# A change to a kernel

A Trainium2 kernel in raw Bass. Each change is traced through the code before it is run; then its result is given, and at the end why.

## The inputs

From the reference program:

~~~python
kernel_name = 'mk_gnn_ffn_d4_gnn_r16_0d3869'
~~~

The reference program's inputs, by name, type and shape:

~~~text
x: float32 [625, 768]
src: int32 [10625]
dst: int32 [10625]
L0_gnn_W: float32 [64, 64]
L0_gnn_attn_l: float32 [1, 12, 64]
L0_gnn_attn_r: float32 [1, 12, 64]
L0_gnn_W_res: float32 [64, 64]
L0_ffn_router_w: float32 [8, 768]
L0_ffn_w1: float32 [8, 768, 192]
L0_ffn_w2: float32 [8, 192, 768]
L1_gnn_W: float32 [768, 768]
L1_gnn_b: float32 [768]
L1_ffn_norm1_w: float32 [768]
L1_ffn_norm1_b: float32 [768]
L1_ffn_qkv_w: float32 [2304, 768]
L1_ffn_qkv_b: float32 [2304]
L1_ffn_proj_w: float32 [768, 768]
L1_ffn_proj_b: float32 [768]
L1_ffn_norm2_w: float32 [768]
L1_ffn_norm2_b: float32 [768]
L1_ffn_w_gate: float32 [768, 8]
L1_ffn_W1: float32 [8, 768, 192]
L1_ffn_b1: float32 [8, 192]
L1_ffn_W2: float32 [8, 192, 768]
L1_ffn_b2: float32 [8, 768]
L2_gnn_W1: float32 [768, 768]
L2_gnn_b1: float32 [768]
L2_gnn_W2: float32 [768, 768]
L2_gnn_b2: float32 [768]
L2_ffn_phi: float32 [4, 1024, 768]
L2_ffn_w1: float32 [4, 768, 192]
L2_ffn_b1: float32 [4, 192]
L2_ffn_w2: float32 [4, 192, 768]
L2_ffn_b2: float32 [4, 768]
L3_gnn_W1: float32 [768, 2048]
L3_gnn_a1_src: float32 [4, 512]
L3_gnn_a1_dst: float32 [4, 512]
L3_gnn_b1: float32 [2048]
L3_gnn_W2: float32 [2048, 768]
L3_gnn_a2_src: float32 [1, 768]
L3_gnn_a2_dst: float32 [1, 768]
L3_gnn_b2: float32 [768]
L3_ffn_router_w: float32 [8, 768]
L3_ffn_up_w: float32 [8, 768, 192]
L3_ffn_down_w: float32 [8, 192, 768]
~~~

## The kernel

This version passes the check below. Parts that the changes do not touch are left out, as marked.

~~~python
from contextlib import ExitStack, contextmanager
import concourse.bass as bass
from concourse import mybir
F32 = mybir.dt.float32
F16 = mybir.dt.float16
BF16 = mybir.dt.bfloat16
I32 = mybir.dt.int32
U32 = mybir.dt.uint32
ALU = mybir.AluOpType
ACT = mybir.ActivationFunctionType
AX = mybir.AxisListType
P = 128
N = 625
T = 125
NT = N // T
D = 768
KD = D // P
# ... lines 18 to 27 left out
        self.eng, self.sem, self.n, self.base = eng, sem, 0, 0
# ... lines 29 to 38 left out
        before = self.base + self.n
# ... lines 40 to 43 left out
        self.base, self.n = before + count * per, 0
class Kit:
    def __init__(self, nc, ctx):
        self.nc, self.ctx, self.stage_no = nc, ctx, 0
    def sb(self, mem, name, shape, dt=F32):
        self.stage_no += 1
        return mem.enter_context(self.nc.sbuf_tensor(f"{name}_{self.stage_no}", shape, dt))
# ... lines 51 to 59 left out
    def bank(self, i):
        return self.ps[:, i * 512:(i + 1) * 512]
def cols(t):
    return slice(t * T, (t + 1) * T)
def row_of(vec, parts, n=None):
    return vec.rearrange("(a n) -> a n", a=1).to_broadcast([parts, vec.shape[0]])
def setup(k, x, src, dst):
# ... lines 67 to 71 left out
    with ExitStack() as mem, k.sems(
# ... lines 73 to 82 left out
        def main(s):
            return k.bank(s)[0:T, 0:512]
        def rest(s):
            return k.bank(5)[0:T, s * REST:(s + 1) * REST] if s < 4 else k.bank(6)[0:T, 0:REST]
# ... lines 87 to 103 left out
        def _(dve):
# ... lines 105 to 112 left out
            with dve.Fori(0, EC // G) as i:
                dve.wait_ge(onehot_used, i + 1)
                for g in range(G):
                    for side in range(2):
                        dve.tensor_scalar(oh[:, g, side, 0:N], ioh[0:T, :], ef[:, side, bass.ds(i * G + g, 1)],
# ... lines 118 to 127 left out
        def _(pe):
            pe.wait_ge(cleared, 1)
            for b in range(7):
                pe.matmul(k.bank(b)[0:T, :], zero[:, 0:T], zero[:], start=True, stop=False, skip_group_check=True)
            with pe.Fori(0, EC // G) as i:
                for g in range(G):
                    pe.wait_ge(onehot_ready, i * (2 * G) + (2 * g + 2))
                    for s in range(NT):
                        for out, a, b in ((main(s), 0, 512), (rest(s), 512, N)):
                            last = pe.matmul(out, oh[:, g, 0, cols(s)], oh[:, g, 1, a:b], start=False, stop=False,
                                             skip_group_check=True)
                last.then_inc(onehot_used, 1)
            pe.matmul(k.bank(6)[0:T, :], zero[:, 0:T], zero[:], start=False, stop=True,
# ... lines 141 to 144 left out
            for d in range(NT):
                if d >= 3:
                    pe.wait_ge(mask_done, d - 2)
                for s in range(NT):
                    last = pe.transpose(k.slot(d % 3)[0:T, TR + s * T:TR + (s + 1) * T], k.C[:, s, cols(d)],
# ... lines 150 to 240 left out
def add_loops(k):
    nc = k.nc
    with ExitStack() as mem, k.sems("own_dve looped deg_ready inverted rooted") as (
            own_dve, looped, deg_ready, inverted, rooted), nc.Block() as block:
        inv = k.sb(mem, "inverse_degree", [T, NT])
        off = k.sb(mem, "off_diagonal", [T, T])
        @block.vector
        def _(dve):
            own = Own(dve, own_dve)
            own.link(dve.tensor_scalar(off[:], k.ident[0:T, 0:T], -1.0, 1.0, ALU.mult, ALU.add))
            for s in range(NT):
                dve.tensor_tensor(k.C[:, s, cols(s)], k.C[:, s, cols(s)], k.ident[0:T, 0:T], ALU.add
                                  ).then_inc(looped, 1)
                own.sign(dve.tensor_tensor(k.MASK[:, s, cols(s)], k.MASK[:, s, cols(s)], off[:], ALU.mult))
            dve.wait_ge(deg_ready, 1)
            dve.reciprocal(inv[:], k.bank(7)[0:T, 0:NT]).then_inc(inverted, 1)
        @block.scalar
        def _(act):
            act.wait_ge(inverted, 1)
            act.activation(k.dinv[:], inv[:], ACT.Sqrt).then_inc(rooted, 1)
        @block.tensor
        def _(pe):
            pe.wait_ge(looped, NT)
            for d in range(NT):
                for s in range(NT):
                    last = pe.matmul(k.bank(7)[0:T, d:d + 1], k.C[:, s, cols(d)], k.ones[0:T, 0:1],
# ... lines 267 to 309 left out
def gat_weights_parts(k, E, rows, r_dram, H, A12, B1, rows_loaded, e_ready, e_free, p_ready, p_free, own_sem, PB):
# ... lines 311 to 313 left out
    def act_head(act, h, b, round_no, nth):
        act.wait_ge(rows_loaded[b], round_no)
        for s in range(NT):
            e = E[(b * NT + s) % 2]
            act.wait_ge(e_free, nth + (s + 1))
            act.activation(e[:, 0, :], rows[b][:, 0, :], ACT.Exp, bias=A12[:, s, bass.ds(h, 1)]).then_inc(e_ready, 1)
            act.activation(e[:, 1, :], rows[b][:, 1, :], ACT.Exp, bias=B1[:, s, bass.ds(h, 1)]).then_inc(e_ready, 1)
# ... lines 321 to 330 left out
def l0_gnn(k, W, al, ar, Wr):
    nc, H, HD = k.nc, 12, 64
    a1_dram, r_dram = k.dram("l0_a", [2 * H, N]), k.dram("l0_r", [2 * H, N])
    with ExitStack() as mem:
        FTX = k.sb(mem, "ft", [T, NT, H, HD + 1])
# ... lines 336 to 338 left out
        with ExitStack() as tmp, k.sems(
# ... lines 340 to 347 left out
            def _(pool):
                pool.memset(Wbd[:], 0.0).then_inc(cleared, 1)
                pool.memset(FTX[:, :, :, HD:HD + 1], 1.0).then_inc(cleared, 1)
            @block.sync
            def _(sp):
# ... lines 353 to 355 left out
                for n, w in enumerate((W, Wr)):
                    for b in range(2):
                        sp.dma_start(Wbd[b * HD:(b + 1) * HD, n, b * HD:(b + 1) * HD], w).then_inc(loaded, 16)
                sp_part(sp)
            @block.tensor
            def _(pe):
                pe.wait_ge(loaded, 64)
                for t in range(NT):
                    if t >= 3:
                        pe.wait_ge(ft_moved, t - 2)
                    for c in range(KD):
                        last = pe.matmul(k.bank(2 * (t % 3) + c // 3)[0:T, (c % 3) * P:(c % 3 + 1) * P],
                                         k.XT[:, c, cols(t)], Wbd[:, 0, :], start=True, stop=True)
# ... lines 369 to 371 left out
            def _(act):
                for t in range(NT):
                    act.wait_ge(product_done, t + 1)
                    out = FTX[:, t, :, 0:HD].rearrange("p (b h) e -> p b h e", b=2)
                    pv = k.slot(t % 3)[0:T].rearrange("p (b n) -> p b n", b=2)[:, :, 0:384]
                    for b in range(2):
                        ins = act.activation(out[:, b], pv[:, b].rearrange("p (h e) -> p h e", e=HD), ACT.Copy)
                    ins.then_inc(ft_moved, 1)
            @block.vector
            def _(dve):
                own = Own(dve, own_dve)
                dve.wait_ge(attn_loaded, 32)
                for t in range(NT):
                    dve.wait_ge(ft_moved, t + 1)
                    for n in range(2):
                        own.link(dve.tensor_tensor(prod[:, n, :].rearrange("p (h e) -> p h e", e=HD),
                                                   FTX[:, t, :, 0:HD],
                                                   attn[:, n, :].rearrange("p (h e) -> p h e", e=HD), ALU.mult))
                        dve.tensor_reduce(A12[:, t, n * H:(n + 1) * H],
                                          prod[:, n, :].rearrange("p (h e) -> p h e", e=HD), AX.X,
# ... lines 392 to 394 left out
        with ExitStack() as tmp, k.sems(
# ... lines 396 to 420 left out
            def _(dve):
# ... lines 422 to 426 left out
                def normalise(h, b):
                    dve.wait_ge(agg_done, h + 1)
                    o = k.bank(b)[0:T, 0:NT * (HD + 1)].rearrange("p (t e) -> p t e", e=HD + 1)
                    own.link(dve.tensor_scalar(den[:], o[:, :, HD:HD + 1], 1e-16, None, ALU.max))
                    own.link(dve.reciprocal(den[:], den[:]))
                    own.link(dve.tensor_tensor(agg[:, :, bass.ds(h * HD, HD)], o[:, :, 0:HD],
                                               den[:].to_broadcast([T, NT, HD]), ALU.mult))
# ... lines 434 to 452 left out
            def _(pe):
                pe.sem_inc(p_free, 2)
                with pe.Fori(0, H // 2) as i:
                    for b in range(2):
                        pe.wait_ge(p_ready, i * (2 * NT) + (b + 1) * NT)
                        pe.wait_ge(agg_free, i * 2 + (b + 1))
                        for d in range(NT):
                            for s in range(NT):
                                last = pe.matmul(k.bank(b)[0:T, d * (HD + 1):(d + 1) * (HD + 1)],
                                                 PB[b][:, s, cols(d)], FTX[:, s, bass.ds(i * 2 + b, 1), :],
# ... lines 463 to 466 left out
                for t in range(NT):
                    if t >= 3:
                        pe.wait_ge(res_used, t - 2)
                    for c in range(KD):
                        last = pe.matmul(k.bank(2 + 2 * (t % 3) + c // 3)[0:T, (c % 3) * P:(c % 3 + 1) * P],
                                         k.XT[:, c, cols(t)], Wbd[:, 1, :], start=True, stop=True)
                    last.then_inc(res_done, 1)
def product(pe, out, pairs):
    for n, (lhsT, rhs) in enumerate(pairs):
        last = pe.matmul(out, lhsT, rhs, start=(n == 0), stop=(n == len(pairs) - 1), skip_group_check=True)
    return last
def wide(pe, slot, parts, pairs):
    for a, n in HALVES:
        last = product(pe, slot[0:parts, MM + a:MM + a + n], pairs(a, n))
# ... lines 481 to 485 left out
def gcn_aggregate(k, src, scale_out):
    def pe_tile(pe, slot, d):
        for b in range(2):
            last = product(pe, slot[0:T, b * 512:b * 512 + 384],
                           [(k.C[:, s, cols(d)], src[:, s, b * 384:(b + 1) * 384]) for s in range(NT)])
        return last
    return pe_tile
def load_weight(sp, buf, w, sem):
    sp.dma_start(buf, w.rearrange("(k p) n -> p k n", p=P)).then_inc(sem, 16)
# ... lines 495 to 506 left out
def l1_gnn(k, W, bias):
    nc = k.nc
    with ExitStack() as mem, k.sems(
# ... lines 510 to 520 left out
        def _(pe):
            pe.wait_ge(w_loaded, 16)
            for t in range(NT):
                if t >= 4:
                    pe.wait_ge(h_ready, t - 3)
                for b in range(2):
                    last = product(pe, k.slot(t % 4)[0:T, b * 512:b * 512 + 384],
                                   [(k.XT[:, c, cols(t)], w[:, c, b * 384:(b + 1) * 384]) for c in range(KD)])
# ... lines 529 to 553 left out
def l2_gnn(k, W1, b1, W2, b2):
    nc = k.nc
    dinv_dram = k.dram("dinv_row", [1, N])
    with ExitStack() as mem, k.sems(
# ... lines 558 to 585 left out
        def _(pe):
# ... lines 587 to 590 left out
            for conv in range(2):
# ... lines 592 to 595 left out
                for t in range(NT):
                    if t >= 3:
                        pe.wait_ge(h_ready, conv * NT + t - 2)
                    for b in range(2):
                        last = product(pe, k.slot(t % 3)[0:T, b * 512:b * 512 + 384],
                                       [(src[:, c, cols(t)], w[:, c, b * 384:(b + 1) * 384]) for c in range(KD)])
# ... lines 602 to 642 left out
def moe(k, router, w1, w2, acted, gating, b1=None, b2=None):
# ... lines 644 to 646 left out
    PAIRC = 2 * F // P
    gates_dram = k.dram("gates", [NE, NP])
    with ExitStack() as mem, k.sems(
# ... lines 650 to 684 left out
        def _(sp):
            sp.dma_start(rw[:], router.rearrange("(k p) e -> p k e", p=P)).then_inc(r_loaded, 16)
            def load_pair(pair, b):
                for e in range(2):
                    sp.dma_start(w1b[b][:, :, e * F:(e + 1) * F], w1v[pair * 2 + e]).then_inc(w1_loaded[b], 16)
            def load_gates(pair, b):
                sp.dma_start(g2[b][:], gates_dram[bass.ds(pair * 2, 2), :]).then_inc(g_loaded[b], 16)
# ... lines 692 to 703 left out
            for pair in range(2, 4):
                sp.wait_ge(up_done, (pair - 1) * PAIRC)
                sp.wait_ge(gate_done, (pair - 1) * PAIRC)
                load_pair(pair, pair % 2)
                load_gates(pair, pair % 2)
        @block.tensor
        def _(pe):
            pe.wait_ge(r_loaded, 16)
            for t in range(NT):
                last = product(pe, k.bank(7)[0:T, t * NE:(t + 1) * NE],
                               [(k.XT[:, c, cols(t)], rw[:, c, :]) for c in range(KD)])
            last.then_inc(logits_done, 1)
            pe.wait_ge(sel_ready, 1)
            def up(chunk):
                pair, b, c = chunk // PAIRC, (chunk // PAIRC) % 2, chunk % PAIRC
                if c == 0:
                    pe.wait_ge(w1_loaded[b], 32 * (pair // 2 + 1))
# ... lines 721 to 724 left out
            def spread(chunk):
                pair, b, c = chunk // PAIRC, (chunk // PAIRC) % 2, chunk % PAIRC
# ... lines 727 to 733 left out
                if c == 0:
                    pe.wait_ge(g_loaded[b], 16 * (pair // 2 + 1))
# ... lines 736 to 748 left out
            for t in range(NT):
                if t >= 3:
                    pe.wait_ge(down_used, t - 2)
                for b in range(2):
                    pairs = [(HT[:, c, cols(t)], w2b[:, c, b * 384:(b + 1) * 384]) for c in range(NC)]
                    if b1 is not None:
                        pairs.append((gT[:, cols(t)], b2s[:, b * 384:(b + 1) * 384]))
                    last = product(pe, k.slot(t % 3)[0:T, b * 512:b * 512 + 384], pairs)
# ... lines 757 to 772 left out
        def _(dve):
# ... lines 774 to 777 left out
            own.link(dve.tensor_copy(lg[:], k.bank(7)[0:T, 0:NT * NE].rearrange("p (t e) -> p t e", e=NE)))
# ... lines 779 to 826 left out
def at(sem_wait, sem, base, const):
    if isinstance(base, int):
        if base + const > 0:
            sem_wait(sem, base + const)
    else:
        assert const > 0
        sem_wait(sem, base + const)
# ... lines 834 to 841 left out
            for t in range(NT):
                last = pe.transpose(k.slot(c % 4)[:, TR + t * T:TR + (t + 1) * T], src[:, t, c * P:(c + 1) * P],
                                    k.ident[0:T, 0:T])
            last.then_inc(turned, 1)
    def dve_part(dve):
        for c in range(KD):
            dve.wait_ge(turned, c + 1)
            dve.tensor_copy(out[:, c, 0:3 * T], k.slot(c % 4)[:, TR:TR + 3 * T]).then_inc(moved_dve, 1)
    def act_part(act):
        for c in range(KD):
            act.wait_ge(turned, c + 1)
            act.activation(out[:, c, 3 * T:N], k.slot(c % 4)[:, TR + 3 * T:TR + N], ACT.Copy).then_inc(moved_act, 1)
    return pe_part, dve_part, act_part
def attention(k, x, qkv_w, qkv_b, qkv_columns, proj_w, proj_b):
    nc, H, HD = k.nc, 12, 64
    SCALE = HD ** -0.5
    GC = 3
    NG = 2 * KD // GC
    with ExitStack() as mem:
        QK = k.sb(mem, "qk", [P, 2 * KD, N])
        V = k.sb(mem, "v", [T, NT, D])
        O = k.sb(mem, "o", [T, NT, D])
        with ExitStack() as tmp, k.sems(
                "w_loaded0 w_loaded1 v_loaded b_loaded qk_done qk_moved v_done v_moved") as (
                w_loaded0, w_loaded1, v_loaded, b_loaded, qk_done, qk_moved, v_done, v_moved), nc.Block() as block:
            w_loaded = [w_loaded0, w_loaded1]
            wg = [k.sb(tmp, "qk_weights", [P, KD, GC * P]) for _ in range(2)]
            wv = k.sb(tmp, "v_weights", [P, KD, D])
            bc = k.sb(tmp, "qkv_bias", [P, 3 * KD])
            vrow = k.sb(tmp, "v_bias", [T, D])
            wsrc = qkv_w.rearrange("(k p) n -> p k n", p=P)
            @block.sync
            def _(sp):
                sp.dma_start(wg[0][:], wsrc[:, :, 0:GC * P]).then_inc(w_loaded[0], 16)
                sp.dma_start(bc[:], qkv_columns).then_inc(b_loaded, 16)
                sp.dma_start(wg[1][:], wsrc[:, :, GC * P:2 * GC * P]).then_inc(w_loaded[1], 16)
                sp.dma_start(wv[:], wsrc[:, :, 2 * D:3 * D]).then_inc(v_loaded, 16)
                sp.dma_start(vrow[:], row_of(qkv_b[2 * D:3 * D], T)).then_inc(b_loaded, 16)
                for g in range(2, NG):
                    sp.wait_ge(qk_done, (g - 1) * GC)
                    sp.dma_start(wg[g % 2][:], wsrc[:, :, g * GC * P:(g + 1) * GC * P]).then_inc(w_loaded[g % 2], 16)
            @block.tensor
            def _(pe):
                pe.sem_inc(qk_moved, GC)
                with pe.Fori(0, NG // 2) as i:
                    for b in range(2):
                        pe.wait_ge(w_loaded[b], i * 16 + 16)
                        for c in range(GC):
                            pe.wait_ge(qk_moved, i * (2 * GC) + (b * GC + c + 1))
                            wide(pe, k.slot(c), P, lambda a, n: [
                                (wg[b][:, kk, c * P:(c + 1) * P], k.XT[:, kk, a:a + n]) for kk in range(KD)]
                                ).then_inc(qk_done, 1)
                pe.wait_ge(v_loaded, 16)
                for t in range(NT):
                    if t >= 1:
                        pe.wait_ge(qk_moved, 2 * KD + min(t, 3))
                    if t >= 4:
                        pe.wait_ge(v_moved, t - 3)
                    for b in range(2):
                        last = product(pe, k.slot((3 + t) % 4)[0:T, b * 512:b * 512 + 384],
                                       [(k.XT[:, c, cols(t)], wv[:, c, b * 384:(b + 1) * 384]) for c in range(KD)])
                    last.then_inc(v_done, 1)
            @block.scalar
            def _(act):
                act.wait_ge(b_loaded, 32)
                with act.Fori(0, NG // 2) as i:
                    for c in range(2 * GC):
                        act.wait_ge(qk_done, i * (2 * GC) + (c + 1))
                        chunk = i * (2 * GC) + c
                        act.activation(QK[:, bass.ds(chunk, 1), :].rearrange("p a n -> p (a n)"),
                                       k.slot(c % GC)[:, MM:MM + N], ACT.Identity, bias=bc[:, bass.ds(chunk, 1)]
                                       ).then_inc(qk_moved, 1)
            @block.vector
            def _(dve):
                dve.wait_ge(b_loaded, 32)
                for t in range(NT):
                    dve.wait_ge(v_done, t + 1)
                    dve.tensor_tensor(split(V[:, t, :]), halves(k.slot((3 + t) % 4)[0:T]), split(vrow[:]), ALU.add
                                      ).then_inc(v_moved, 1)
        with ExitStack() as tmp, k.sems(
# ... lines 922 to 928 stand in the diff
            nb = k.sb(tmp, "minus_max", [T, 2])
            sums = k.sb(tmp, "sums", [T, 4])
            inv = k.sb(tmp, "inverse", [T, 2])
            PU = 2 * NT
            BODY, U = 2 * PU, H * NT
            PEEL, LOOPS = 3, 2
            def s_ap(u):
                return k.slot(u % 2)[0:T, MM:MM + N]
# ... lines 937 to 943 stand in the diff
                    step(0, u)
                with eng.Fori(0, LOOPS) as i:
                    for j in range(PEEL, PEEL + BODY):
                        step(i * BODY, j)
                for u in range(PEEL + LOOPS * BODY, U):
                    step(0, u)
                after()
            def head(base, j):
                return base // NT + j // NT
            def own_after_max(base, j):
                return base * 2, j + 1 + max(j - 3, 0) if isinstance(base, int) else 2 * j - 2
            def own_after_norm(base, j):
# ... lines 956 to 966 stand in the diff
                    if isinstance(base, int) and base + j >= U:
# ... lines 968 to 978 stand in the diff
                    at(pe.wait_ge, e_done, base, j + 1)
                    at(pe.wait_ge, moved_dve, base, j)
                    at(pe.wait_ge, moved_act, base, j)
                    for c in range(NT):
                        last = pe.transpose(t_ap()[:, c, :], PR[j % 2][:, cols(c)], k.ident[0:T, 0:T])
                    last.then_inc(t_done, 1)
                def mix(base, j):
# ... lines 986 to 993 stand in the diff
                    scores(base, j + 2)
                    if not (isinstance(base, int) and base + j == 0):
                        mix(base, j - 1)
                def before():
                    scores(0, 0)
                    scores(0, 1)
                steps(pe, before, step, lambda: mix(0, U - 1))
            @block.scalar
            def _(act):
                def exps(base, j):
                    if isinstance(base, int) and base + j >= U:
                        return
                    at(act.wait_ge, maxed, base, j + 1)
                    at(act.wait_ge, t_done, base, j - 1)
                    act.activation(PR[j % 2][:], s_ap(j), ACT.Exp, bias=nb[:, j % 2:j % 2 + 1], scale=SCALE,
                                   accum_out=sums[:, j % 4:j % 4 + 1]).then_inc(e_done, 1)
                def move(base, j):
                    at(act.wait_ge, t_done, base, j + 1)
                    at(act.wait_ge, av_done, base, j - 1)
                    act.activation(PT[j % 2][:, 3:NT, :], t_ap()[:, 3:NT, :], ACT.Copy).then_inc(moved_act, 1)
                def step(base, j):
                    exps(base, j + 1)
                    move(base, j)
                steps(act, lambda: exps(0, 0), step, lambda: None)
            @block.vector
            def _(dve):
                def maxima(base, j):
                    if isinstance(base, int) and base + j >= U:
                        return
                    at(dve.wait_ge, s_done, base, j + 1)
                    at(dve.wait_ge, e_done, base, j - 1)
                    dve.tensor_reduce(mx[:, j % 2:j % 2 + 1], s_ap(j), AX.X, ALU.max).then_inc(own_dve, 1)
                    at(dve.wait_ge, own_dve, *own_after_max(base, j))
                    dve.tensor_scalar(nb[:, j % 2:j % 2 + 1], mx[:, j % 2:j % 2 + 1], -SCALE, None, ALU.mult
                                      ).then_inc(maxed, 1)
                def move(base, j):
                    at(dve.wait_ge, t_done, base, j + 1)
                    at(dve.wait_ge, av_done, base, j - 1)
                    dve.tensor_copy(PT[j % 2][:, 0:3, :], t_ap()[:, 0:3, :]).then_inc(moved_dve, 1)
                def norm(base, j):
# ... lines 1034 to 1041 stand in the diff
                    maxima(base, j + 2)
                    if not (isinstance(base, int) and base + j == 0):
                        norm(base, j - 1)
                def before():
                    maxima(0, 0)
                    maxima(0, 1)
                steps(dve, before, step, lambda: norm(0, U - 1))
        with ExitStack() as tmp, k.sems(
                "w_loaded b_loaded turned moved_dve moved_act biased done used") as (
                w_loaded, b_loaded, turned, moved_dve, moved_act, biased, done, used), nc.Block() as block:
            wp = k.sb(tmp, "proj_weights", [P, KD, D])
            OT = k.sb(tmp, "o_features", [P, KD, N])
            row = k.sb(tmp, "proj_bias", [T, D])
            pe_part, dve_part, act_part = turn_parts(k, O, OT, turned, moved_dve, moved_act)
            @block.sync
            def _(sp):
                sp.dma_start(row[:], row_of(proj_b, T)).then_inc(b_loaded, 16)
                load_weight(sp, wp[:], proj_w, w_loaded)
            @block.gpsimd
            def _(pool):
                pool.wait_ge(b_loaded, 16)
                for t in range(NT):
                    pool.tensor_tensor(x[:, t, :], x[:, t, :], row[:], ALU.add).then_inc(biased, 1)
            @block.scalar
            def _(act):
                act_part(act)
            @block.tensor
            def _(pe):
                pe_part(pe)
                pe.wait_ge(w_loaded, 16)
                pe.wait_ge(moved_dve, KD)
                pe.wait_ge(moved_act, KD)
                for t in range(NT):
                    if t >= 4:
                        pe.wait_ge(used, t - 3)
                    for b in range(2):
                        last = product(pe, k.slot(t % 4)[0:T, b * 512:b * 512 + 384],
                                       [(OT[:, c, cols(t)], wp[:, c, b * 384:(b + 1) * 384]) for c in range(KD)])
                    last.then_inc(done, 1)
            @block.vector
            def _(dve):
                dve_part(dve)
                for t in range(NT):
                    dve.wait_ge(done, t + 1)
                    dve.wait_ge(biased, t + 1)
                    xs = split(x[:, t, :])
                    dve.tensor_tensor(xs, xs, halves(k.slot(t % 4)[0:T]), ALU.add).then_inc(used, 1)
def l1_ffn(k, a):
    nc = k.nc
    w = {n[7:]: v for n, v in a.items() if n.startswith("L1_ffn_")}
    with ExitStack() as mem:
        Y = k.sb(mem, "y_normed", [T, NT, D])
        layer_norm(k, k.XN, Y, k.XT, w["norm1_w_columns"], w["norm1_b_columns"])
    attention(k, k.XN, w["qkv_w"], w["qkv_b"], w["qkv_b_columns"], w["proj_w"], w["proj_b"])
    with ExitStack() as mem:
        Y = k.sb(mem, "y_normed", [T, NT, D])
        layer_norm(k, k.XN, Y, k.XT, w["norm2_w_columns"], w["norm2_b_columns"], add_to=k.X)
    moe(k, w["w_gate"], w["W1"], w["W2"], ACT.Gelu, "logits", w["b1_columns"], w["b2"])
def l2_ffn(k, phi, w1, b1, w2, b2):
    nc = k.nc
    NE, S, F = 4, 1024, 192
    NS = NE * S // P
    ES = S // P
    F2 = F - P
    G = 2
    top_dram = k.dram("top_row", [1, N])
    with ExitStack() as mem:
        XW = k.XN
        GT = [ap[:].rearrange("p k n -> p (k n)")[:, 0:NE * N].rearrange("p (e n) -> p e n", n=N)
              for ap in (k.XT, k.XN)]
        HS = k.sb(mem, "hidden", [P, NS, F + 1])
        with ExitStack() as lmem:
            L = k.sb(lmem, "logits", [P, NS, N])
            M = k.sb(lmem, "running_max", [P, N])
            with ExitStack() as tmp, k.sems("w_loaded done moved") as (w_loaded, done, moved), nc.Block() as block:
                w = k.sb(tmp, "w1", [P, KD, NE * F])
                @block.sync
                def _(sp):
                    for e in range(NE):
                        sp.dma_start(w[:, :, e * F:(e + 1) * F], w1[e].rearrange("(k p) f -> p k f", p=P)
                                     ).then_inc(w_loaded, 16)
                @block.tensor
                def _(pe):
                    pe.wait_ge(w_loaded, 16 * NE)
                    for t in range(NT):
                        if t >= 4:
                            pe.wait_ge(moved, t - 3)
                        for b in range(2):
                            last = product(pe, k.slot(t % 4)[0:T, b * 512:b * 512 + 384],
                                           [(k.XT[:, c, cols(t)], w[:, c, b * 384:(b + 1) * 384]) for c in range(KD)])
# ... lines 1132 to 1143 left out
            with ExitStack() as tmp, k.sems(
# ... lines 1145 to 1161 left out
                def h_ap(j):
                    return k.bank(6 + j % 2)[:, 0:F]
                @block.sync
                def _(sp):
                    def load(chunk, b):
                        sp.dma_start(ph[b][:], phv[:, :, bass.ts(chunk, P)]).then_inc(phi_loaded[b], 16)
# ... lines 1168 to 1176 left out
                def _(pe):
                    def logits(base, b):
                        at(pe.wait_ge, phi_loaded[b], (base // G) * 16, 16)
                        at(pe.wait_ge, copied, base, b - 1)
                        at(pe.wait_ge, e_done, base, b - 1)
                        wide(pe, k.slot(b), P, lambda a, n: [
                            (ph[b][:, c, :], k.XT[:, c, a:a + n]) for c in range(KD)]).then_inc(l_done, 1)
                    def turn(base, b):
                        at(pe.wait_ge, e_done, base, b + 1)
                        at(pe.wait_ge, t_moved, base, b)
                        for t in range(NT):
                            last = pe.transpose(t_ap()[:, t, :], DT[b][:, cols(t)], k.ident[:])
                        last.then_inc(t_done, 1)
                    def hidden(base, b):
                        at(pe.wait_ge, t_moved, base, b + 1)
                        at(pe.wait_ge, h_moved, base, b - 1)
                        e = base // ES
                        product(pe, h_ap(b), [(DN[b][:, t, :], XW[:, t, bass.ds(e * F, F)]) for t in range(NT)]
                                ).then_inc(h_done, 1)
                    def pair(base, next_):
# ... lines 1197 to 1214 left out
                    pair(0, G)
                    with pe.Fori(1, NS // G - 1) as i:
                        for b in range(G):
                            pe.wait_ge(e_done, i * G + (b + 1))
                            pe.wait_ge(t_moved, i * G + b)
                            for t in range(NT):
                                last = pe.transpose(t_ap()[:, t, :], DT[b][:, cols(t)], k.ident[:])
# ... lines 1222 to 1225 left out
                            product(pe, h_ap(b), [(DN[b][:, t, :], XW[:, t, bass.ds(((i * G) // ES) * F, F)])
                                                  for t in range(NT)]).then_inc(h_done, 1)
                    pair(NS - G, None)
                @block.vector
                def _(dve):
                    own = Own(dve, own_dve)
                    def chunk_max(base, b):
                        at(dve.wait_ge, l_done, base, b + 1)
# ... lines 1234 to 1236 left out
                    def finish(base, b):
                        at(dve.wait_ge, t_done, base, b + 1)
                        at(dve.wait_ge, h_done, base, b - 1)
# ... lines 1240 to 1242 left out
                        at(dve.wait_ge, h_done, base, b + 1)
                        own.link(dve.scalar_tensor_tensor(
                            HS[:, bass.ds(base + b, 1), 0:F].rearrange("p a n -> p (a n)"), h_ap(b), rc[:, b:b + 1],
# ... lines 1246 to 1254 left out
                    with own.loop(NS // G - 2, 2 * 5) as i0:
                        i = i0 + 1
                        for b in range(G):
# ... lines 1258 to 1268 left out
                            own.link(dve.scalar_tensor_tensor(
                                HS[:, bass.ds(i * G + b, 1), 0:F].rearrange("p a n -> p (a n)"), h_ap(b),
                                rc[:, b:b + 1], row[:, bass.ds((i * G) // ES, 1), :].rearrange("p a n -> p (a n)"),
# ... lines 1272 to 1276 left out
                def _(act):
                    def exps(base, b):
                        at(act.wait_ge, maxed, base, b + 1)
                        at(act.wait_ge, t_done, base, b - 1)
                        at(act.wait_ge, h_moved, base, b - 1)
                        act.activation(DT[b][:], l_ap(b), ACT.Exp, bias=nm[:, b:b + 1], accum_out=cs[:, b:b + 1]
                                       ).then_inc(e_done, 1)
                        act.activation(L[:, bass.ds(base + b, 1), :].rearrange("p a n -> p (a n)"), l_ap(b), ACT.Copy
# ... lines 1285 to 1287 left out
                    with act.Fori(1, NS // G) as i:
                        for b in range(G):
# ... lines 1290 to 1294 left out
                            act.activation(L[:, bass.ds(i * G + b, 1), :].rearrange("p a n -> p (a n)"), l_ap(b),
                                           ACT.Copy).then_inc(copied, 1)
            with ExitStack() as tmp, k.sems(
# ... lines 1298 to 1304 left out
                def chunk_of(ap, n):
                    return ap[:, bass.ds(n, 1), :].rearrange("p a n -> p (a n)")
                @block.scalar
                def _(act):
# ... lines 1309 to 1312 left out
                    with act.Fori(0, NE) as e:
# ... lines 1314 to 1317 left out
                        act.activation(GT[1][0:F2 + 1, bass.ds(e, 1), :].rearrange("p a n -> p (a n)"),
# ... lines 1319 to 1336 left out
                def _(pe):
                    for t in range(NT):
                        last = pe.transpose(k.slot(2)[0:T, t * P:(t + 1) * P], M[:, cols(t)], k.ident[:])
# ... lines 1340 to 1360 left out
                def _(dve):
# ... lines 1362 to 1367 left out
                    with dve.Fori(0, NE) as e:
# ... lines 1369 to 1373 left out
                        dve.tensor_copy(GT[0][:, bass.ds(e, 1), :].rearrange("p a n -> p (a n)"),
                                        k.slot(0)[:, MM:MM + N]).then_inc(g_moved, 1)
        with ExitStack() as tmp, k.sems("w_loaded ones_done done inverted used own_dve") as (
                w_loaded, ones_done, done, inverted, used, own_dve), nc.Block() as block:
            w2b = k.sb(tmp, "w2", [P, NE, 2, D + 1])
            inv = k.sb(tmp, "inverse", [T, NT])
# ... lines 1380 to 1391 left out
            def _(pe):
                pe.wait_ge(w_loaded, 48 * NE)
                pe.wait_ge(ones_done, 2)
                for t in range(NT):
                    if t >= 4:
                        pe.wait_ge(used, t - 3)
                    for b in range(2):
                        n = 384 + b
                        last = product(pe, k.slot(t % 4)[0:T, b * 512:b * 512 + n],
                                       [(GT[c][0:p, e, cols(t)], w2b[0:p, e, c, b * 384:b * 384 + n])
# ... lines 1402 to 1404 left out
            def _(dve):
                for t in range(NT):
                    dve.wait_ge(done, t + 1)
                    dve.reciprocal(inv[:, t:t + 1], k.slot(t % 4)[0:T, 512 + 384:512 + 385]).then_inc(inverted, 1)
                    dve.wait_ge(inverted, t + 1)
                    x = split(k.X[:, t, :])
                    dve.scalar_tensor_tensor(x, halves(k.slot(t % 4)[0:T]), inv[:, t:t + 1], x, ALU.mult, ALU.add
                                             ).then_inc(used, 1)
def l3_gnn(k, W1, s1, d1, b1, W2, s2, d2, b2):
    nc, H, HD = k.nc, 4, 512
    K2 = H * HD // P
    a_dram, r_dram = k.dram("l3_a", [2 * H, N]), k.dram("l3_r", [2 * H, N])
    a_dram2, r_dram2 = k.dram("l3_a2", [2, N]), k.dram("l3_r2", [2, N])
    with ExitStack() as mem:
        ZT = k.sb(mem, "z_features", [P, K2, N])
        with ExitStack() as hmem:
            H1 = k.sb(hmem, "h1", [T, NT, H * HD])
            A12 = k.sb(hmem, "a12", [T, NT, 2 * H])
            B1 = k.sb(hmem, "b1", [T, NT, H])
            with ExitStack() as tmp, k.sems(
# ... lines 1425 to 1428 left out
                wb = [k.sb(tmp, "w1_head", [P, KD, HD]) for _ in range(2)]
                ar = k.sb(tmp, "attn", [T, 2, H * HD])
                junk = k.sb(tmp, "junk", [T, 2, HD])
# ... lines 1432 to 1435 left out
                def _(sp):
                    for h in range(H):
                        if h >= 2:
                            sp.wait_ge(done, (h - 1) * NT)
                        sp.dma_start(wb[h % 2][:], wv[:, :, h * HD:(h + 1) * HD]).then_inc(w_loaded[h % 2], 16)
# ... lines 1441 to 1445 left out
                def _(pe):
                    for h in range(H):
                        pe.wait_ge(w_loaded[h % 2], 16 * (h // 2 + 1))
                        for t in range(NT):
# ... lines 1450 to 1452 left out
                            product(pe, k.bank(n % 6)[0:T, :], [(k.XT[:, c, cols(t)], wb[h % 2][:, c, :])
# ... lines 1454 to 1456 left out
                def _(act):
                    for h in range(H):
                        for t in range(NT):
                            n = h * NT + t
                            act.wait_ge(done, n + 1)
                            act.activation(H1[:, t, h * HD:(h + 1) * HD], k.bank(n % 6)[0:T, :], ACT.Copy
                                           ).then_inc(moved, 1)
                @block.vector
                def _(dve):
                    dve.wait_ge(a_loaded, 32)
                    for h in range(H):
                        for t in range(NT):
                            n = h * NT + t
                            dve.wait_ge(moved, n + 1)
                            for side in range(2):
                                if n >= 1:
                                    dve.wait_ge(scored, 2 * n - 1 + side)
                                dve.tensor_tensor_reduce(
                                    junk[:, side, :], H1[:, t, h * HD:(h + 1) * HD], ar[:, side, h * HD:(h + 1) * HD],
# ... lines 1476 to 1479 left out
            with ExitStack() as tmp, k.sems(
# ... lines 1481 to 1491 left out
                FC = HD // P
# ... lines 1493 to 1559 left out
        with ExitStack() as tmp, k.sems(
# ... lines 1561 to 1581 left out
            def _(pe):
                for b in range(2):
                    pe.wait_ge(w_loaded[b], 16)
                    for t in range(NT):
# ... lines 1586 to 1588 left out
                        product(pe, k.bank(n % 6)[0:T, 0:384], [(ZT[:, c, cols(t)], wb[b][:, c, :])
# ... lines 1590 to 1592 left out
            def _(act):
                for b in range(2):
                    for t in range(NT):
                        n = b * NT + t
                        act.wait_ge(done, n + 1)
                        act.activation(H2[:, t, b * 384:(b + 1) * 384], k.bank(n % 6)[0:T, 0:384], ACT.Copy
# ... lines 1599 to 1611 left out
        with ExitStack() as tmp, k.sems(
# ... lines 1613 to 1635 left out
            def _(pe):
                pe.sem_inc(p_free, 1)
                pe.wait_ge(p_ready, NT)
                for d in range(NT):
                    if d >= 4:
                        pe.wait_ge(used, d - 3)
                    for b in range(2):
                        n = 384 + b
                        last = product(pe, k.slot(d % 4)[0:T, b * 512:b * 512 + n],
                                       [(PB[0][:, s, cols(d)], H2[:, s, b * 384:b * 384 + n]) for s in range(NT)])
# ... lines 1646 to 1742 left out
~~~

## The check

Each version is built for the chip and then run in the instruction-level simulator with its race detector on. The run must end, and the outputs must be finite and agree with the reference within bounds. A version can fail by a data race, a semaphore race, a deadlock, NaN or inf, wrong values, a read of memory that it has not written, or a refusal by the build. The simulator fills memory that was never written with NaN and refuses most reads of bytes that still belong to an earlier tile. The race detector takes semaphore waits and drains, with what follows from them, as order. Queue order serves between TensorE's matmuls and transposes, except in the row-tile case below; on another engine it does not order a compute instruction's write after an earlier compute instruction's read, whatever the distance. It also counts as data races, when nothing orders them, two engines on one PSUM bank and 32-partition quadrant, reads included; two matmuls from different row tiles of one tiling mode into one bank and quadrant; and two Pool instructions in which different Q7 cores both read or both write the same 16 partitions, the cores being counted from each operand's start partition. A wait on an engine's compute instruction covers its earlier compute instructions. Most reads of SBUF or PSUM bytes last written under another tensor's name are refused, padding included.

## Change 1, to the kernel above

~~~diff
--- before.py
+++ after.py
@@ -922,7 +922,7 @@
                 "pair_ready s_done maxed e_done t_done moved_dve moved_act av_done normed own_dve") as (
                 pair_ready, s_done, maxed, e_done, t_done, moved_dve, moved_act, av_done, normed, own_dve), \
                 nc.Block() as block:
-            QS = [k.sb(tmp, "pair", [P, 2, N]) for _ in range(2)]
+            QS = [k.sb(tmp, "pair", [P, 3, N]) for _ in range(2)]
             PR = [k.sb(tmp, "probs", [T, N]) for _ in range(2)]
             PT = [k.sb(tmp, "probs_turned", [T, NT, T]) for _ in range(2)]
             mx = k.sb(tmp, "max", [T, 2])
@@ -937,7 +937,7 @@
             def t_ap():
                 return k.slot(2)[0:T, TR:TR + N].rearrange("p (t n) -> p t n", n=T)
             def av_ap(u):
-                return k.bank(6 + u % 2)[0:T, 0:HD]
+                return k.bank(6 + u % 2)[0:T, 0:2 * HD]
             def steps(eng, before, step, after):
                 before()
                 for u in range(PEEL):
@@ -956,11 +956,19 @@
                 return base * 2, min(j + 4, U) + j + 1 if isinstance(base, int) else 2 * j + 5
             @block.gpsimd
             def _(pool):
+                for buf in QS:
+                    for b in range(2):
+                        other = slice((1 - b) * HD, (2 - b) * HD)
+                        pool.memset(buf[other, b, :], 0.0).then_inc(pair_ready, 1)
                 for pair in range(KD):
                     if pair >= 2:
                         pool.wait_ge(s_done, (pair - 1) * PU)
-                    for n in range(2):
-                        pool.tensor_copy(QS[pair % 2][:, n, :], QK[:, n * KD + pair, :]).then_inc(pair_ready, 1)
+                    for b in range(2):
+                        own = slice(b * HD, (b + 1) * HD)
+                        pool.tensor_copy(QS[pair % 2][own, b, :], QK[own, pair, :]).then_inc(pair_ready, 1)
+                        pool.wait_ge(pair_ready, 3 * pair + b + 5)
+                    pool.tensor_copy(QS[pair % 2][:, 2, :], QK[:, KD + pair, :]).then_inc(pair_ready, 1)
+                    pool.wait_ge(pair_ready, 3 * pair + 7)
             @block.tensor
             def _(pe):
                 def scores(base, j):
@@ -968,11 +976,11 @@
                         return
                     pair, b, t = j // PU, (j // NT) % 2, j % NT
                     if j % PU == 0:
-                        at(pe.wait_ge, pair_ready, base // PU * 2, 2 * pair + 2)
+                        at(pe.wait_ge, pair_ready, base // PU * 3, 3 * pair + 7)
                     at(pe.wait_ge, e_done, base, j - 1)
-                    q = QS[pair % 2][b * HD:(b + 1) * HD, 0, cols(t)]
+                    q = QS[pair % 2][:, b, cols(t)]
                     for a, n in HALVES:
-                        last = pe.matmul(s_ap(j)[:, a:a + n], q, QS[pair % 2][b * HD:(b + 1) * HD, 1, a:a + n],
+                        last = pe.matmul(s_ap(j)[:, a:a + n], q, QS[pair % 2][:, 2, a:a + n],
                                          start=True, stop=True)
                     last.then_inc(s_done, 1)
                 def turn(base, j):
@@ -986,8 +994,8 @@
                     at(pe.wait_ge, moved_dve, base, j + 1)
                     at(pe.wait_ge, moved_act, base, j + 1)
                     at(pe.wait_ge, normed, base, j - 1)
-                    h = head(base, j)
-                    product(pe, av_ap(j), [(PT[j % 2][:, c, :], V[:, c, bass.ds(h * HD, HD)]) for c in range(NT)]
+                    pair = base // PU + j // PU
+                    product(pe, av_ap(j), [(PT[j % 2][:, c, :], V[:, c, bass.ds(pair * 2 * HD, 2 * HD)]) for c in range(NT)]
                             ).then_inc(av_done, 1)
                 def step(base, j):
                     turn(base, j)
@@ -1034,8 +1042,8 @@
                     at(dve.wait_ge, av_done, base, j + 1)
                     dve.reciprocal(inv[:, j % 2:j % 2 + 1], sums[:, j % 4:j % 4 + 1]).then_inc(own_dve, 1)
                     at(dve.wait_ge, own_dve, *own_after_norm(base, j))
-                    h = head(base, j)
-                    dve.tensor_scalar(O[:, j % NT, bass.ds(h * HD, HD)], av_ap(j), inv[:, j % 2:j % 2 + 1], None,
+                    h, b = head(base, j), (j // NT) % 2
+                    dve.tensor_scalar(O[:, j % NT, bass.ds(h * HD, HD)], av_ap(j)[:, b * HD:(b + 1) * HD], inv[:, j % 2:j % 2 + 1], None,
                                       ALU.mult).then_inc(normed, 1)
                 def step(base, j):
                     move(base, j)
~~~

### Trace

1. The diff, hunk by hunk.
 - QS grows from [P, 2, N] to [P, 3, N], in two buffers.
 - `av_ap` widens from 64 to 128 columns in banks 6 and 7.
 - Pool gains four memsets. It now makes three copies per pair instead of two, with a self-wait on `pair_ready` after each.
 - `scores` waits for `3 * pair + 7` with base factor 3. It takes q from plane b and k from plane 2, both on 128 partitions.
 - `mix` multiplies by the 128 V columns of a pair.
 - `norm` reads the 64 columns of its own head.

2. Space. One QS buffer is 3·625·4 = 7500 B, so two are 15000 B. PR adds 5000 B and PT adds 5000 B, with small tiles besides, about 25 KB in all. The preceding scope of the same function, under the same QK, V and O, held wg 2·9216, wv 18432, vrow 3072 and bc 72, which is 40008 B. The peak is not raised.

3. Pool, values of `pair_ready`. Four memsets give 4. For pair 0, copy b=0 gives 5 and waits `3*0+0+5` = 5; copy b=1 gives 6 and waits 6; the k copy gives 7 and waits 7. For pair 1 the values are 8, 9 and 10, against waits of 8, 9 and 10. For pair 5 they are 20, 21 and 22, against 20, 21 and 22. No wait asks for more than has been issued, so Pool cannot stall on itself.

4. Which bytes are written? For b=0, `other` is slice(64, 128), so plane 0 is zeroed in its upper half. For b=1 it is slice(0, 64), so plane 1 is zeroed in its lower half. This is done for both buffers. The copies fill plane 0 at 0:64, plane 1 at 64:128 and plane 2 on all 128 partitions. Every byte of the three planes has a writer under its own name before value 7 (buffer 0) or 10 (buffer 1). Later pairs rewrite only the `own` halves and plane 2, so the zeros survive.

5. Do different Q7 cores write the same partitions without order? The cores count from the operand's start partition, so a 64-partition operand at 64 runs on cores 0 to 3, while a full operand runs on cores 4 to 7 for 64..127. The Trainium skill's GPSIMD page says that consecutive Pool instructions are no barrier between cores.
 - The four memsets all use cores 0 to 3, on 64..127 or on 0..63, so each 16-partition group keeps one core.
 - Copy b=0 of pair 0 follows memsets without a wait. It is on 0:64 with cores 0 to 3, the same assignment.
 - Copy b=1, on 64:128 with cores 0 to 3, comes after wait 5.
 - The plane-2 copy, with cores 4 to 7 on 64..127, comes after wait 6.
 - The next pair's copies come after wait 7.
 - The reads of QK have the same starts as the writes, so the same waits divide them.

 The change of core on 64..127 always has `pool.wait_ge(pair_ready, 3 * pair + b + 5)` or `3 * pair + 7` in between.

6. Reuse of a QS buffer. Pair 2 writes buffer 0 after `pool.wait_ge(s_done, (pair - 1) * PU)`, which is 10. Units 0..9 are the scores of pair 0, and `s_done` rises once per unit after the last half. Pair 5 waits for 40, when units 0..39 (pairs 0 to 3) are read; it reuses pair 3's buffer. That covers all three planes, since each unit's matmuls read its q plane and plane 2.

7. PE wait values. U = 60, PEEL = 3, BODY = 20, LOOPS = 2. `before` calls scores(0, 0), which waits 7 for pair 0. In the loop, `scores(base, j + 2)` runs j+2 over 5..24, and the wait is emitted at 10 and 20.
 - i=0: base part 0. Unit 10 waits 10 (pair 1, exact) and unit 20 waits 13 (pair 2, exact).
 - i=1: base is 20, so the base part is 2·3 = 6. Unit 30 waits 16 (pair 3: 3·3+7 = 16). Unit 40 waits 19 (pair 4: 12+7 = 19).
 - Tail: scores(0, 50) waits 22 (pair 5).

 Each value is reached only by that pair's k copy, and all increments come from Pool. Is there a deadlock? Pair 2's copies need s_done 10, reached from pair 0 alone, while unit 20 asks for 13. Pair 5 needs s_done 40, which PE reaches before unit 50. The chain advances.

8. Score values. q plane b holds the 64 features of head 2·pair+b and zeros for the other head. Plane 2 holds both heads' k. The 128-row contraction gives q_b·k_b plus zero times finite k. `QK[own, pair, :]` and `QK[:, KD + pair, :]` are the two chunks that the old n=0 and n=1 copies took. The buffer index `pair % 2` in the loop ignores base, but base adds 2i pairs, which is even. Plane b comes from `(j // NT) % 2`, and base adds 4 heads, also even.

9. Row tiles. The operands now start at partition 0 with 128 rows, so the matmuls of successive units no longer alternate between two 64-row tiles. The removed alternation leaves one row position, and queue order serves there. The output s_ap keeps its slots, and `e_done` at j-1 still precedes the rewrite of slot u%2.

10. `mix`. The pair is `base // PU + j // PU`. At i=1, mix takes j-1 from 2 to 21: j-1=2 gives 2+0 = pair 2 (unit 22), and j-1=21 gives 2+2 = pair 4 (unit 41). Both are right. The last unit, 59, gives 5 and columns 640..767 of 768, in bounds. `ds(pair * 2 * HD, 2 * HD)` matches heads 2·pair and 2·pair+1.

11. PSUM of av. The 128 fp32 columns are 512 B in one bank, each bank holding one group whose first matmul has start. Could the wider write hit an unfinished norm? `mix` waits `normed` at j-1, so the norm of unit j-2, the previous user of that bank, is complete. The transposes use `k.slot(2)`, as before. The definition of slot is left out, but neither that slot nor bank 6 or 7 has moved.

12. `norm` reads `av_ap(j)[:, b * HD:(b + 1) * HD]` after `av_done` j+1. For unit 5, head 1, b=1, it reads columns 64..127, which are probs times V of head 1. In the loop at i=1, unit 27 has j=7, b=1, and head 4+1 = 5, odd, so it agrees. The output is [T, 64] and the input is [T, 64], with one PSUM tensor input. That is legal for VectorE. The own_dve counts are untouched: one reciprocal and one reduce still increment it.

13. Legality of the new operands. The memsets and copies on Pool are SBUF to SBUF, start at 0 or 64, and are fp32. The local names `own`, `other` and `b` inside the pool function hide nothing used there. The new expression `base // PU * 3` has the form of the former `* 2`.

14. Weighing. No fault was found. The riskiest new access is the full-partition copy into plane 2, next to half-partition copies by other Q7 cores. It is closed by `pool.wait_ge(pair_ready, 3 * pair + b + 5)` before it and `3 * pair + 7` after it. The forecast is that the version passes. What remains open is the omitted slot helper.

Verdict before the run: it passes the check (chance of passing: 92 in 100).

### Result

The version passed the check.

## Why change 1 passed

A near version failed with a data race:

~~~text
RaceCondition: Serialization hazard (Pool instruction with Q7 core 0 reading SBUF partitions 64-79 then Pool instruction with Q7 core 4 reading SBUF partitions 64-79): the earlier instruction is Pool instruction #27 and engine Pool is only synchronized with Pool instructions through #21 when the current instruction issues; two Q7 cores both reading, or both writing, the same 16 SBUF partitions at the same time can corrupt data and hang the Pool engine (seen on trn2 hardware). Make the Pool engine wait for the earlier instruction's completion before it issues the current one.
Earlier instruction:
[cut]
~~~

From that version to this one:

~~~diff
--- before.py
+++ after.py
@@ -967,5 +967,7 @@
                         own = slice(b * HD, (b + 1) * HD)
                         pool.tensor_copy(QS[pair % 2][own, b, :], QK[own, pair, :]).then_inc(pair_ready, 1)
+                        pool.wait_ge(pair_ready, 3 * pair + b + 5)
                     pool.tensor_copy(QS[pair % 2][:, 2, :], QK[:, KD + pair, :]).then_inc(pair_ready, 1)
+                    pool.wait_ge(pair_ready, 3 * pair + 7)
             @block.tensor
             def _(pe):
~~~

The easiest place to break was Pool's change of core assignment on partitions 64 to 127. In a Pool compute instruction the cores are counted from the operand's start partition. `pool.tensor_copy(QS[pair % 2][own, b, :], QK[own, pair, :])` with b=1 starts at 64, so core 0 handles 64-79. `pool.tensor_copy(QS[pair % 2][:, 2, :], QK[:, KD + pair, :])` starts at 0, so core 4 handles the same partitions. The check states this counting, and the message shows both assignments and gives the rule; the Trainium skill's GPSIMD page adds that consecutive Pool instructions are no barrier between cores.

`pool.wait_ge(pair_ready, 3 * pair + b + 5)` holds back the plane-2 copy until the b=1 copy is complete: 6 of 6 for pair 0, 21 of 21 for pair 5. `pool.wait_ge(pair_ready, 3 * pair + 7)` separates the plane-2 copy from the next pair's b=1 copy; the next pair's wait after its b=0 copy, for `3 * pair + 8` in this pair's numbering, covers that change of core as well.

The near version lacks exactly these two waits. Its message names core 0 and then core 4, both reading 64-79: likely the b=1 copy's read of `QK` and the following plane-2 copy's read. It does not name the lines or the pair. The opposite order, core 4 then core 0 in the next pair, is not shown by that message; a version lacking only the second wait was not run.

The trace in hindsight. The forecast was right. Step 5 decided it, by mapping cores from the start partitions and naming both waits around the plane-2 copy. The counts of step 3 hold: four memsets, then 5, 6, 7 for pair 0 and 20, 21, 22 for pair 5.
Step 9 is false in "the matmuls of successive units no longer alternate": the old row tile followed `(j // NT) % 2`, so it changed every 5 units, not at each one. The conclusion on queue order is unaffected.
Step 11 rested partly on the left-out definition of `slot`. The simulator pass settles that doubt for the check; it settles nothing about the chip.

To carry over, when a Pool copy of a partition half is placed beside a full-partition Pool copy, count the Q7 cores from each operand's start partition, for reads as well as writes, and find a completion wait or an explicit drain wherever different cores both read or both write the same 16 partitions.
